# A change to a kernel

A Trainium2 kernel in raw Bass. Each change is traced through the code before it is run; then its result is given, and at the end why.

## The kernel

This version passes the check below. Parts that the changes do not touch are left out, as marked.

~~~python
from contextlib import ExitStack
import concourse.bass as bass
from concourse import mybir
ALU = mybir.AluOpType
ACT = mybir.ActivationFunctionType
AX = mybir.AxisListType
F32 = mybir.dt.float32
BF16 = mybir.dt.bfloat16
I32 = mybir.dt.int32
U32 = mybir.dt.uint32
ds = bass.ds
SP, PE = mybir.EngineType.SP, mybir.EngineType.PE
P = 128
MASKED = -1e30
EPS = 1e-5
SATURATED = 16.6355
UNROLL = 4
def bass_adaln_attention_moe(nc, x, wq, wk, wv, wo, gate_w, w_gate, w_up, w_down, ws_gate, ws_up,
                             ws_down, cond, w_mod, out):
    B, T, D = x.shape
    NE, _, M = w_gate.shape
    H, SINKS, WINDOW = 16, 4, 128
    DH = D // H
    SCALE = DH ** -0.5
    TOPK, ROUTE_SCALE = 2, 2.5
    C = D // P
    CH = H // C
    HG = H // 4
    TPB = T // P
    TILES = B * TPB
    GROUP = 4
    GPB = TPB // GROUP
    CAP = B * T // P + 1
    MAX_TILES = (B * T * TOPK - NE) // P + NE
    MAX_TILES += -MAX_TILES % UNROLL
    MIN_TILES = B * T * TOPK // P
    SURE = MIN_TILES + UNROLL
    SPARE = SURE + 2 * UNROLL - MIN_TILES
    TABLE = MAX_TILES + UNROLL
    ROWS = (NE * CAP + SPARE) * P
    NB = B * SINKS
    DA = DH + 1
    DX = D + 2
    NPAD = NE + SPARE
    HALVES = B * GPB
    SEG = HALVES * NE
    PER_HALF = GROUP * P * TOPK // P
    ROUND = 2.0 ** 23
    NR = NE + 2 * M
    assert WINDOW == P and D == 2 * P and M == P and H * SINKS == 64
    with ExitStack() as ctx:
        def sb(name, shape, dt=F32):
            return ctx.enter_context(nc.sbuf_tensor(name, shape, dt))
        def sem(name):
            return ctx.enter_context(nc.semaphore(name))
        slots = nc.dram_tensor("slots", (ROWS, DX), F32, kind="Internal").ap()
        ys = nc.dram_tensor("ys", (TOPK * B * T + NPAD * P, D), F32, kind="Internal").ap()
        mod_rows_out = nc.dram_tensor("mod_rows_out", (B, 4 * D), F32, kind="Internal").ap()
        bank = [ctx.enter_context(nc.psum_tensor(f"bank{i}", [P, 512], F32)) for i in range(8)]
# ... lines 60 to 99 left out
        GA, SB_, CB, GB = range(4)
        NORMED = slice(0, 2), slice(2, TPB - 1), slice(TPB - 1, TPB)
# ... lines 102 to 104 left out
        def norm_no(b, n):
            return norms.index(f"{n}{b}") + 1
        PT_BANK = 6, 6, 4, 6, 5
# ... lines 108 to 178 left out
        seg_end = table_mem[3][:, 0:SEG]
# ... lines 180 to 185 left out
        n_fours = sb("n_fours", [1, 2])
        silu_first = sb("silu_first", [1, 1])
        tab = sb("tab", [1, 2 * TABLE], I32)
        misc = sb("misc", [1, NE + 1], I32)
# ... lines 190 to 193 left out
        PAIR = 2
        PAIRS = TILES // PAIR
        AHEAD = 2 * (HALVES - 2)
        got_mem = [h_flat[:, n * 1024:(n + 1) * 1024] for n in range(2)]
        got_mem += [wmod_flat[:, n * 1024:(n + 1) * 1024] for n in range(3)] + [pt_flat[:, 1024:2048]]
        RING = len(got_mem)
        got_mem = [got_mem[p % RING] for p in range(AHEAD)]
        got_mem += [w_gu[:, n * 1024:(n + 1) * 1024] for n in range(PAIRS - AHEAD)]
        got_pair = [m.rearrange("p (t n d) -> p t n d", t=PAIR, n=TOPK) for m in got_mem]
        LAG = 2 * UNROLL
        def half_loaded(h):
            return (h + 1) * PER_HALF + NE
        def weigh_at(t):
            d, odd = divmod(t - half_loaded(0) - LAG - 2, 2)
            return d if d >= 0 and not odd and d < TILES else None
        def first_bank(d):
            return bank[4] if d < HEAD else bank[d % 2]
        HEAD = sum(weigh_at(t) is not None for t in range(SURE))
        names = """
# ... lines 213 to 221 left out
        rank_read slots_ready
        cnt_ps seg_ready seg_ps tb tables waited_apart e_ready part_ready both_ready gated_ready out_ready saved
        """.split()
        S = {n: sem(n) for n in names}
        ld_x = [sem(f"ld_x{b}") for b in range(B)]
# ... lines 227 to 230 left out
            y_out""".split()]
        scattered = [sem(f"scattered{j}") for j in range(0, TPB, 2)]
        got_in = [sem(f"got_in{r}") for r in range(RING)]
        got_last = ld_x[0:PAIR]
        def got(d, n):
            return got_pair[d // PAIR][:, d % PAIR, n, :]
        def xcols(t):
            return xs[:, ds(t * D, D)]
        def mbc(b, kind, n=1):
            return mod_bc[:, ds(b * (4 * D) + kind * D, n * D)]
        class Chain:
            def __init__(self, eng, s, i=0, per=0, at=0):
                self.eng, self.s, self.i, self.per, self.n = eng, s, i, per, at
            def done(self, ins, alone=False):
                ins.then_inc(self.s, 1)
                self.n += 1
                wait = wait_apart if alone else type(self.eng).wait_ge
                wait(self.eng, self.s, self.i * self.per + self.n)
        def wait_apart(eng, s, value):
            eng.wait_ge(s, value)
            if not isinstance(value, int):
                eng.sem_inc(S["waited_apart"], 1)
        def row_col(t):
            return t if t < SURE - 1 else SURE + t % UNROLL
        def pad_rows(j):
            return pads[:, 2 * j:2 * j + DX]
        def pad_experts(eng, engine, first):
            rows = nc.values_load_multi_w_load_instructions(
                misc[0:1, first:first + NE // 2], (engine,), min_val=0, max_val=ROWS - P,
                skip_runtime_bounds_check_because="a count of at most all tokens, on its expert's first row")[1]
            for j, row in enumerate(rows):
                eng.dma_start(slots[ds(row, P), :], pad_rows(first + j)).then_inc(S["pad_dmas"], 16)
        def tile_count(eng):
            last4 = eng.value_load(misc[0:1, NE:NE + 1], min_val=SURE // UNROLL,
                                   max_val=MAX_TILES // UNROLL - 1)
            return last4, eng.snap(last4 + 1)
        def table(engine, first, n, top):
            return nc.values_load_multi_w_load_instructions(
                tab[0:1, ds(first, n)], (engine,), min_val=0, max_val=top,
                skip_runtime_bounds_check_because="the experts' numbers and tiles are clamped where the table is made")[1]
        block = ctx.enter_context(nc.Block())
        @block.sync
        def _(sp):
# ... lines 274 to 284 left out
            for b in range(B):
                dst = xs[:, b * TPB * D:(b + 1) * TPB * D].rearrange("p (j d) -> p j d", d=D)
                sp.dma_start(dst, x[b].rearrange("(j p) d -> p j d", p=P)).then_inc(ld_x[b], 16)
                if b == 0:
                    sp.dma_start(w_route[:, :, NE:NE + M], chunks(ws_gate)).then_inc(S["ld_ws"], 16)
# ... lines 290 to 298 left out
            for b in range(B):
                sp.wait_ge(ld_x[b], 16)
                j = b * TPB + TPB - 2
                sp.dma_start(xs[P - SINKS:P, j * D:(j + 1) * D],
# ... lines 303 to 311 left out
            for s in range(SPARE):
                r = (NE * CAP + s) * P
                sp.dma_start(slots[r:r + P, :], pad_rows(NE + s)).then_inc(S["pad_dmas"], 16)
            sp.wait_ge(S["tables"], 1)
            pad_experts(sp, SP, 0)
            sp.wait_ge(S["tables"], 2)
            last4, fours = tile_count(sp)
            sp.wait_ge(S["pad_dmas"], 16 * (SPARE + NE))
            for s in scattered:
                sp.wait_ge(s, 2 * 16 * TOPK * B)
            def load(row, k):
                sp.dma_start(xt[:, k, :], slots[ds(row, P), :]).then_inc(xt_in[k], 16)
            def load_rows(p):
                t = p * PAIR
                sp.dma_start(got_pair[p], ys[t * TOPK * P:(t + PAIR) * TOPK * P, :]
                             .rearrange("(t p n) d -> p t n d", t=PAIR, n=TOPK)).then_inc(got_in[p % RING], 16)
            def save(t, n):
                sp.wait_ge(S["out_ready"], t + n)
                b, j = divmod(t, TPB)
                sp.dma_start(out[b, j * P:(j + n) * P, :].rearrange("(t p) d -> p t d", p=P),
                             xs[:, t * D:(t + n) * D].rearrange("p (t d) -> p t d", d=D)).then_inc(S["saved"], 16)
            def half_done(h):
                for k in range(UNROLL):
                    sp.wait_ge(y_out[k], half_loaded(h) // UNROLL * 16)
            for t in range(SURE + UNROLL):
                k, n = t % UNROLL, t // UNROLL
                if k == 0:
                    rows = table(SP, TABLE + t, UNROLL, ROWS - P)
                if n > 0:
                    sp.wait_ge(ex_tr_ps[k], n)
                    sp.wait_ge(row_ready[k], n)
                load(rows[k], k)
                h, at = divmod(t - half_loaded(0) - LAG, PER_HALF)
                if 0 <= h < HALVES - 3 and at < 2:
                    if at == 0:
                        half_done(h)
                    load_rows(2 * h + at)
                h = h - 2
                if h >= 0 and at == 0:
                    save(h * GROUP, GROUP)
            h = HALVES - 3
            half_done(h)
            load_rows(2 * h)
            load_rows(2 * h + 1)
            with sp.Fori(SURE // UNROLL, fours) as u:
                rows = table(SP, u * UNROLL + TABLE + UNROLL, UNROLL, ROWS - P)
                n = sp.snap(u + 1)
                for k in range(UNROLL):
                    wait_apart(sp, ex_tr_ps[k], n)
                    wait_apart(sp, row_ready[k], n)
                    load(rows[k], k)
            for k in range(UNROLL):
                wait_apart(sp, y_out[k], fours * 16)
                wait_apart(sp, xt_in[k], fours * 16 + 16)
            for p in range(AHEAD, PAIRS - 1):
                load_rows(p)
            p = PAIRS - 1
            for i in range(PAIR):
                t = p * PAIR + i
                sp.dma_start(got_pair[p][:, i], ys[t * TOPK * P:(t + 1) * TOPK * P, :]
                             .rearrange("(p n) d -> p n d", n=TOPK)).then_inc(got_last[i], 16)
            for t in range(HALVES // 2 * GROUP - GROUP, TILES - GROUP, GROUP):
                save(t, GROUP)
            for t in range(TILES - GROUP, TILES):
                save(t, 1)
            sp.wait_ge(S["saved"], 16 * (HALVES - 1 + GROUP))
        @block.gpsimd
        def _(pool):
            c = Chain(pool, S["const"])
# ... lines 381 to 433 left out
            def rsqrt(b, n, r):
                pool.wait_ge(S["ln_veps"], norm_no(b, n))
                pool.tensor_tensor(rstd[:, r], veps[:, r], minus_half[:, r], ALU.pow).then_inc(S["ln_rstd"], 1)
            def scatter(j):
                for k in range(TOPK):
                    pool.indirect_dma_start(
                        out=slots, out_offset=bass.IndirectOffsetOnAxis(ap=slot_i[:, k, j:j + 1], axis=0),
                        in_=h_sb[:, j, :], in_offset=None).then_inc(scattered[j // 2], 16)
            def norms_ahead(b):
                pool.wait_ge(S["ln_veps"], norm_no(b, "a"))
                pool.tensor_tensor(at_rs[:, 1:2], at_rs[:, 0:1], minus_half[:, 0:1], ALU.pow)\
                    .then_inc(S["ln_rstd"], 1)
                rsqrt(b, 0, NORMED[0])
# ... lines 447 to 468 left out
            pool.wait_ge(S["slots_ready"], B * GPB)
            for j in range(GROUP, TPB):
                scatter(j)
            pool.wait_ge(S["tables"], 2)
            last4, fours = tile_count(pool)
            def put(col, k):
                pool.indirect_dma_start(out=ys, out_offset=bass.IndirectOffsetOnAxis(ap=row_i[:, col:col + 1], axis=0),
                                        in_=y_sb[:, k, :], in_offset=None).then_inc(y_out[k], 16)
            def add_out(d):
                pool.wait_ge(S["gated_ready"], d + 1)
                pool.tensor_tensor(xcols(d), xcols(d), got(d, 0), ALU.add).then_inc(S["out_ready"], 1)
# ... lines 480 to 482 left out
                d = weigh_at(t - 2)
                if d is not None:
                    add_out(d)
            with pool.Fori(SURE // UNROLL, fours) as u:
                n = pool.snap(u + 1)
                for k in range(UNROLL):
                    wait_apart(pool, ex_y_sb[k], n)
# ... lines 490 to 493 left out
        def _(act):
# ... lines 495 to 512 left out
            def tanh(b, j):
                act.wait_ge(S["gu_ps"], b * TPB + j)
                act.activation(sg[:, (j - 1) % UNROLL, :], bank[1][:, NE:NE + M], ACT.Tanh, scale=0.5)\
                    .then_inc(S["tanh_ready"], 1)
            def act_copy(b, j):
                act.wait_ge(S["aps_ready"], b * TPB + j - 1)
                copy(act_t[:, (j - 2) % UNROLL, :], bank[2][:, 0:P]).then_inc(S["act_t_sb"], 1)
            def h_copy(b, j):
                act.wait_ge(S["tr_ps"], b * TPB + j + 1)
                copy(ht[:, j % UNROLL, :, :].rearrange("p c n -> p (c n)"), bank[0][:, 0:D]).then_inc(S["tr_sb"], 1)
            def at_exp(b, g):
                act.wait_ge(S["at_sub"], b * (HG + 1) + g + 1)
                if g == HG:
                    act.activation(p_sink[:], p_sink[:], ACT.Exp, scale=SCALE).then_inc(S["at_exp"], 1)
                    return
                for i in range(4):
                    h = 4 * g + i
                    last = act.activation(p_win[:, h, :], bank[4 + g % 2][:, i * P:(i + 1) * P], ACT.Exp, scale=SCALE,
                                          bias=less_max[:, h:h + 1])
                last.then_inc(S["at_exp"], 1)
            def at_probs(b, g):
                act.wait_ge(S["at_pt"], b * (HG + 1) + g + 1)
                if g < HG:
                    copy(pt_win[:, 4 * g:4 * g + 4, :].rearrange("p h n -> p (h n)"), bank[PT_BANK[g]][:])\
                        .then_inc(S["at_pts"], 1)
                else:
                    copy(pt_sink[:], bank[PT_BANK[g]][0:H * SINKS, 0:P]).then_inc(S["at_pts"], 1)
            def second_keys(b, heads):
                for i in heads:
                    last = act.activation(kt_bd[:, 1, i, :], bank[4][:, 2 * P:3 * P], ACT.Copy,
                                          scale=own_rows[:, i:i + 1])
                if i == CH - 1:
                    last.then_inc(S["at_qs"], 1)
# ... lines 546 to 594 left out
            act_copy(B, 1)
            act.wait_ge(S["tables"], 1)
            pad_experts(act, mybir.EngineType.Activation, NE // 2)
            act.activation(e_neg[:], val_all[:].rearrange("p k t -> p (k t)"), ACT.Exp, scale=-1.0)\
                .then_inc(S["e_ready"], 1)
            act.activation(silu_first[:], ones_row[0:1, 0:1], ACT.Silu)
            act.wait_ge(S["tables"], 2)
            last4, fours = tile_count(act)
            def ex_h(k, n):
                act.wait_ge(ex_tr_ps[k], n)
                copy(ht[:, k, :, :].rearrange("p c n -> p (c n)"), bank[k % 2][:, 0:D]).then_inc(ex_ht[k], 1)
            def ex_weights(k, e):
                copy(w_now[:, k % 2, :, :], w_gu[:].rearrange("p (c n) -> p c n", c=C)[:, :, ds(e, 2 * M)])\
                    .then_inc(ex_w[k], 1)
            def ex_s(k, n):
                act.wait_ge(ex_gu_ps[k], n)
                act.activation(sg[:, k, :], bank[2 + k % 2][:, 0:P], ACT.Silu).then_inc(ex_silu[k], 1)
            def weigh(d):
                p, i = divmod(d, PAIR)
                if p < PAIRS - 1:
                    act.wait_ge(got_in[p % RING], 16 * (p // RING + 1))
                else:
                    act.wait_ge(got_last[i], 2 * 16)
                if d > 0:
                    act.wait_ge(S["both_ready"], d if d < HEAD else d - 1)
                act.activation(first_bank(d)[:, 0:D], got(d, 0), ACT.Copy, scale=w_tok[:, d:d + 1])\
                    .then_inc(S["part_ready"], 1)
            act.wait_ge(S["ld_exp"], 16 * (2 * C + 1))
            ACTE = mybir.EngineType.Activation
# ... lines 624 to 626 left out
            for t in range(SURE):
                k, n = t % UNROLL, t // UNROLL + 1
                if k == UNROLL - 1:
                    e = table(ACTE, t + 1, UNROLL, (NE - 1) * 2 * M)
                ex_weights((k + 1) % UNROLL, e[(k + 1) % UNROLL])
                ex_h((k + 1) % UNROLL, n if k < UNROLL - 1 else n + 1)
                ex_s(k, n)
                d = weigh_at(t)
                if d is not None:
                    weigh(d)
            with act.Fori(SURE // UNROLL, fours) as u:
                e = table(ACTE, u * UNROLL + 1, UNROLL, (NE - 1) * 2 * M)
                n = act.snap(u + 1)
                for k in range(UNROLL - 1):
                    ex_weights(k + 1, e[k])
                    ex_h(k + 1, n)
                    ex_s(k, n)
                ex_weights(0, e[UNROLL - 1])
                ex_h(0, n + 1)
                ex_s(UNROLL - 1, n)
            wait_apart(act, ex_ht[0], fours + 1)
            for d in range(HEAD, TILES):
                weigh(d)
        @block.tensor
        def _(pe):
            mm = nc.tensor.matmul
            def transpose(o, i):
                n = i.shape[0]
                return nc.tensor.transpose(o, i, ident[0:n, 0:n])
            def at_tr(b):
                pe.wait_ge(S["at_xn"], b + 1)
                for k in range(C):
                    last = transpose(bank[7][:, k * P:(k + 1) * P], at_xn_sb[:, k * P:(k + 1) * P])
                last.then_inc(S["at_xnt"], 1)
# ... lines 661 to 738 left out
            def at_qkv(b):
                pe.wait_ge(S["at_h"], b * C + C)
                for w, c, o, s in ((wk_sb, 0, bank[5][:, 0:P], "at_k"), (wq_sb, 0, bank[4][:, 0:P], None),
                                   (wq_sb, 1, bank[4][:, P:2 * P], None), (wk_sb, 1, bank[4][:, 2 * P:3 * P], "at_q")):
                    for k in range(C):
                        last = mm(o, w[:, k, c * P:(c + 1) * P], at_ht[:, k, :], start=(k == 0), stop=(k == C - 1))
                    if s:
                        last.then_inc(S[s], 1)
                for k in range(C):
                    last = mm(bank[6][:, 0:D], at_ht[:, k, :], wv_sb[:, k, :], start=(k == 0), stop=(k == C - 1))
                last.then_inc(S["at_v"], 1)
            def at_sinks(b):
                pe.wait_ge(S["at_qs"], b * 2 + 1)
                for c in range(C):
                    last = mm(bank[7][:, c * CH * SINKS:(c + 1) * CH * SINKS], qt[:, c, :],
                              sink_kt[:, c, :, ds(b * SINKS, SINKS)], start=True, stop=True)
                last.then_inc(S["at_log"], 1)
            def at_logits(b, g):
                o = bank[4 + g % 2][:]
                if g >= 2:
                    pe.wait_ge(S["at_exp"], b * (HG + 1) + g - 1)
                if g == 0:
                    pe.wait_ge(S["at_ks"], b + 1)
                    pe.wait_ge(S["at_qs"], b * 2 + 2)
                mm(o, ident_b[:], causal_b[:].unsqueeze(1).to_broadcast([P, 4, P]), start=True, stop=False,
                   skip_group_check=True)
                c, i = divmod(4 * g, CH)
                mm(o, qt[:, c, :], kt_bd[:, c, i:i + 4, :].rearrange("p i n -> p (i n)"), start=False, stop=True,
                   skip_group_check=True).then_inc(S["at_log"], 1)
            def at_probs_t(b, g):
                (wait_apart if g == HG else type(pe).wait_ge)(pe, S["at_exp"], b * (HG + 1) + g + 1)
                if g in (1, 3):
                    pe.wait_ge(S["at_pts"], b * (HG + 1) + (g + 1) // 2)
                if g == HG:
                    transpose(bank[PT_BANK[g]][0:H * SINKS, 0:P], p_sink[:].rearrange("q h k -> q (h k)"))\
                        .then_inc(S["at_pt"], 1)
                    return
                for i in range(4):
                    last = transpose(bank[PT_BANK[g]][:, i * P:(i + 1) * P], p_win[:, 4 * g + i, :])
                last.then_inc(S["at_pt"], 1)
            def at_values(b):
                wait_apart(pe, S["at_pts"], b * (HG + 1) + HG + 1)
                mm(bank[7][:, 0:H * DA], pt_sink[:], sink_v[:, ds(b * (H * DA), H * DA)], start=True, stop=False,
                   skip_group_check=True)
                for h in range(H):
                    last = mm(bank[7][:, h * DA:(h + 1) * DA], pt_win[:, h, :], v_aug[:, h, :], start=False,
                              stop=(h == H - 1), skip_group_check=True)
                last.then_inc(S["at_o"], 1)
            def at_out_t(b):
                pe.wait_ge(S["at_on"], b + 1)
                for k in range(C):
                    last = transpose(bank[6][:, k * P:(k + 1) * P],
                                     o_n[:].rearrange("q h s -> q (h s)")[:, k * P:(k + 1) * P])
                last.then_inc(S["at_ot"], 1)
            def at_project(b):
                pe.wait_ge(S["at_ots"], b + 1)
                for k in range(C):
                    last = mm(bank[5][:, 0:D], o_t[:, k, :], wo_sb[:, k, :], start=(k == 0), stop=(k == C - 1))
                last.then_inc(S["at_out"], 1)
            def tr(b, j):
                pe.wait_ge(S["h_ready"], b * TPB + j + 1)
                for k in range(C):
                    last = transpose(bank[0][:, k * P:(k + 1) * P], h_sb[:, j, k * P:(k + 1) * P])
                last.then_inc(S["tr_ps"], 1)
            def gate_up(b, j, first=False):
                pe.wait_ge(S["tr_sb"], b * TPB + j)
                if not first or j >= 2:
                    pe.wait_ge(S["act_ready"], b * TPB + j - 1)
                    pe.wait_ge(S["lg_ready"], b * TPB + j - 1)
                for k in range(C):
                    last = mm(bank[1][:, 0:NR], ht[:, (j - 1) % UNROLL, k, :], w_route[:, k, :],
                              start=(k == 0), stop=(k == C - 1))
                last.then_inc(S["gu_ps"], 1)
            def act_tr(b, j, first=False):
                pe.wait_ge(S["act_ready"], b * TPB + j - 1)
                if not first or j >= 3:
                    pe.wait_ge(S["act_t_sb"], b * TPB + j - 2)
                transpose(bank[2][:, 0:P], act_sb[:, (j - 2) % UNROLL, :]).then_inc(S["aps_ready"], 1)
            def down(b, j, first=False):
                pe.wait_ge(S["act_t_sb"], b * TPB + j - 2)
                if j == 3:
                    pe.wait_ge(S["wsd_ready"], b + 1)
                if not first or j >= 4:
                    pe.wait_ge(S["y_added"], b * TPB + j - 3)
                if j == 2 or j == GROUP + 2:
                    pe.wait_ge(S["rank_read"], b * GPB + j // GROUP)
                mm(bank[3][:, 0:D], act_t[:, (j - 3) % UNROLL, :], wsd_gated[:], start=True, stop=True)\
                    .then_inc(S["y_ps"], 1)
# ... lines 827 to 905 left out
            pe.wait_ge(S["rt_ch"], RT_CH * GPB * B - AFTER_COUNTED)
            mm(bank[0][:, 0:SEG], ones_b[:], counted_b[:, 1:, :].rearrange("p l e -> p (l e)"), start=True, stop=True)\
                .then_inc(S["cnt_ps"], 1)
            down(B, 2)
            pe.wait_ge(S["seg_ready"], 1)
            mm(bank[4][:, 0:2 * P], ones_b[:], seg_diag[:].rearrange("p n t -> p (n t)"), start=True, stop=True)\
                .then_inc(S["seg_ps"], 1)
            pe.wait_ge(S["tables"], 2)
            pe.wait_ge(S["ld_exp"], 16 * (2 * C + 1))
            last4, fours = tile_count(pe)
            def ex_tr(k, n):
                pe.wait_ge(xt_in[k], n * 16)
                for c in range(C):
                    last = transpose(bank[k % 2][:, c * P:(c + 1) * P], xt[:, k, c * P:(c + 1) * P])
                last.then_inc(ex_tr_ps[k], 1)
            def ex_gu(k, n):
                pe.wait_ge(ex_ht[k], n)
                for half in range(2):
                    for c in range(C):
                        last = mm(bank[2 + k % 2][:, half * P:(half + 1) * P],
                                  w_now[:, k % 2, c, half * M:(half + 1) * M],
                                  ht[:, k, c, :], start=(c == 0), stop=(c == C - 1))
                last.then_inc(ex_gu_ps[k], 1)
            def ex_dn(k, e, n):
                pe.wait_ge(ex_act_sb[k], n)
                mm(bank[6 + k % 2][:, 0:D], act_t[:, k, :], w_dn[:, ds(e, D)], start=True, stop=True)\
                    .then_inc(ex_y_ps[k], 1)
            e = table(PE, 0, UNROLL, (NE - 1) * 2 * M)
            ex_tr(0, 1)
            for t in range(SURE):
                k, n = t % UNROLL, t // UNROLL + 1
                ex_tr((k + 1) % UNROLL, n if k < UNROLL - 1 else n + 1)
                if t == 1:
                    pe.wait_ge(S["y_added"], TILES)
                ex_gu(k, n)
                if t >= 1:
                    ex_dn((k - 1) % UNROLL, e[(k - 1) % UNROLL], n if k >= 1 else n - 1)
                if k == 0 and t > 0:
                    e = table(PE, t, UNROLL, (NE - 1) * 2 * M)
            with pe.Fori(SURE // UNROLL, fours) as u:
                e = table(PE, u * UNROLL - 1, UNROLL + 1, (NE - 1) * 2 * M)
                n = pe.snap(u + 1)
                for k in range(UNROLL):
                    ex_tr((k + 1) % UNROLL, n if k < UNROLL - 1 else n + 1)
                    ex_gu(k, n)
                    ex_dn((k - 1) % UNROLL, e[k], n if k >= 1 else u)
            e = table(PE, last4 * UNROLL + UNROLL - 1, 1, (NE - 1) * 2 * M)
            ex_dn(UNROLL - 1, e[0], fours)
        @block.vector
        def _(dve):
# ... lines 956 to 958 left out
            def at_norm(b, at):
                at.done(v.bn_stats(at_stats[:], xcols(b * TPB + TPB - 1)), alone=True)
                at.done(v.bn_aggr(at_mv[:], at_stats[:]))
                v.tensor_scalar(at_rs[:, 0:1], at_mv[:, 1:2], EPS, None, ALU.add).then_inc(S["ln_veps"], 1)
            def at_xn(b):
                dve.wait_ge(S["ln_rstd"], norm_no(b, "a"))
                v.tensor_scalar(at_xn_sb[:], xcols(b * TPB + TPB - 1), at_mv[:, 0:1], at_rs[:, 1:2], ALU.subtract,
                                ALU.mult).then_inc(S["at_xn"], 1)
            def at_modulate(b):
                dve.wait_ge(S["at_xnt"], b + 1)
                for k in range(C):
                    v.tensor_scalar(at_ht[:, k, :], bank[7][:, k * P:(k + 1) * P],
                                    mod_col[:, ds(b + (C + k) * B, 1)], mod_col[:, ds(b + k * B, 1)],
                                    ALU.mult, ALU.add).then_inc(S["at_h"], 1)
            def at_keys(b):
                dve.wait_ge(S["at_k"], b + 1)
                v.tensor_tensor(kt_bd[:, 0, :, :], bank[5][:, 0:P].unsqueeze(1).to_broadcast([P, CH, P]),
                                own_rows[:].unsqueeze(2).to_broadcast([P, CH, P]), ALU.mult).then_inc(S["at_ks"], 1)
            def at_sink_max(b, at):
                dve.wait_ge(S["at_log"], b * (HG + 1) + 1)
                at.done(v.tensor_reduce(m_sink[:], ls, AX.X, ALU.max))
            def at_less_max(b, g, at):
                dve.wait_ge(S["at_log"], b * (HG + 1) + g + 2)
                hs = slice(4 * g, 4 * g + 4)
                at.done(v.tensor_reduce(m_win[:, hs], lws[g], AX.X, ALU.max))
                at.done(v.tensor_tensor(m_all[:, hs], m_win[:, hs], m_sink[:, hs], ALU.max))
                v.tensor_scalar(less_max[:, hs], m_all[:, hs], -SCALE, None, ALU.mult).then_inc(S["at_sub"], 1)
            def at_sinks_less_max(b):
                v.tensor_tensor(p_sink[:], ls, m_all[:].unsqueeze(2).to_broadcast([P, H, SINKS]), ALU.subtract)\
                    .then_inc(S["at_sub"], 1)
            def at_normalise(b, at):
                dve.wait_ge(S["at_o"], b + 1)
                ob = bank[7][:, 0:H * DA].rearrange("q (h s) -> q h s", h=H)
                at.done(v.reciprocal(rden[:], ob[:, :, DH]))
                v.tensor_tensor(o_n[:], ob[:, :, 0:DH], rden[:].unsqueeze(2).to_broadcast([P, H, DH]), ALU.mult)\
                    .then_inc(S["at_on"], 1)
            def at_add(b, at):
                dve.wait_ge(S["at_out"], b + 1)
                at.done(v.tensor_tensor(o_g[:], bank[5][:, 0:D], mbc(b, GA), ALU.mult))
                tail = xcols(b * TPB + TPB - 1)
                v.tensor_tensor(tail, tail, o_g[:], ALU.add).then_inc(S["at_x"], 1)
            def norm_stats(b, n, ln):
                r = range(TPB)[NORMED[n]]
                for j in r:
                    v.bn_stats(st[:, j, :], xcols(b * TPB + j)).then_inc(S["ln_ch"], 1)
                    ln.n += 1
                dve.wait_ge(S["ln_ch"], ln.n)
                for j in r:
                    v.bn_aggr(mv[:, j, :], st[:, j, :]).then_inc(S["ln_ch"], 1)
                    ln.n += 1
                dve.wait_ge(S["ln_ch"], ln.n)
                v.tensor_scalar(veps[:, NORMED[n]], mv[:, NORMED[n], 1], EPS, None, ALU.add)\
                    .then_inc(S["ln_veps"], 1)
            def h_tile(b, j, first):
                dve.wait_ge(S["ln_rstd"], norm_no(b, 0 if j < 2 else 1 if j < TPB - 1 else 2))
                v.scalar_tensor_tensor(centred[:, j % 2, :], xcols(b * TPB + j), mv[:, j, 0:1], mbc(b, CB),
                                       ALU.subtract, ALU.mult).then_inc(S["h_cent"], 1)
                if not first:
                    dve.wait_ge(scattered[j // 2], b * (2 * 16 * TOPK))
                wait_apart(dve, S["h_cent"], b * TPB + j + 1)
                v.scalar_tensor_tensor(h_sb[:, j, 0:D], centred[:, j % 2, :], rstd[:, j:j + 1], mbc(b, SB_),
                                       ALU.mult, ALU.add).then_inc(S["h_ready"], 1)
            def activation(b, j):
                k = (j - 1) % TPB
                dve.wait_ge(S["tanh_ready"], b * TPB + j)
                v.scalar_tensor_tensor(act_sb[:, k % UNROLL, :], sg[:, k % UNROLL, :], 1.0, bank[1][:, NE + M:NR],
                                       ALU.add, ALU.mult).then_inc(S["act_ch"], 1)
                v.tensor_scalar(logit[:, k, :], bank[1][:, 0:NE], SATURATED, None, ALU.min)\
                    .then_inc(S["lg_ready"], 1)
                wait_apart(dve, S["act_ch"], b * TPB + j)
                v.scalar_tensor_tensor(act_sb[:, k % UNROLL, :], bank[1][:, NE:NE + M], 0.5,
                                       act_sb[:, k % UNROLL, :], ALU.mult, ALU.mult).then_inc(S["act_ready"], 1)
                wait_apart(dve, S["lg_ready"], b * TPB + j)
                v.max(top_v[:, k, :], logit[:, k, :]).then_inc(S["top_ch"], 1)
                wait_apart(dve, S["top_ch"], b * (2 * TPB) + 2 * j - 1)
                v.max_index(top_i[:, k, :], top_v[:, k, :], logit[:, k, :]).then_inc(S["top_ch"], 1)
            def add_y(b, j):
                dve.wait_ge(S["y_ps"], b * TPB + j - 2)
                x = xcols(b * TPB + j - 3)
                v.tensor_tensor(x, x, bank[3][:, 0:D], ALU.add).then_inc(S["y_added"], 1)
# ... lines 1039 to 1061 left out
                def count():
                    rt.done(v.tensor_tensor(counted_b[:, half + 1, :], counted_b[:, half, :], mask_sum[:], ALU.add))
# ... lines 1064 to 1072 left out
            def placed(b, j, rt):
                g = 1 if j == 1 else 0
                dve.wait_ge(S["rank_read"], b * GPB + 1 - g)
                for n in range(TOPK):
                    rt.done(v.tensor_tensor(at_place[:, n, :, :], place[:], hot[:, n, :, :], ALU.mult))
                rt.done(v.tensor_reduce(slot_f[:], at_place[:], AX.X, ALU.add))
                r = slice(g * GROUP, (g + 1) * GROUP)
                v.tensor_copy(slot_i[:, :, r], slot_f[:]).then_inc(S["slots_ready"], 1)
# ... lines 1081 to 1166 left out
            for b in range(B):
# ... lines 1168 to 1202 left out
                if b + 1 < B:
                    dve.wait_ge(ld_x[b + 1], 16)
                    at_norm(b + 1, at)
                    norm_stats(b + 1, 0, ln)
# ... lines 1207 to 1237 left out
            v.tensor_tensor(misc[:, 0:NE], bank[0][0:1, SEG - NE:SEG], expert_row[0:1, :], ALU.add)\
                .then_inc(S["tables"], 1)
            v.memset(seg_k[:, 0:NE], 0.0).then_inc(S["tb"], 1)
            tb.n += 1
# ... lines 1242 to 1245 left out
            tb.done(v.tensor_tensor_scan(seg_end, ones_row[:], seg_n, 0.0, ALU.mult, ALU.add))
            v.tensor_scalar(seg_at[:, SEG:], seg_end[:, SEG - 1:], -1.0, None, ALU.mult).then_inc(S["tb"], 1)
            tb.n += 1
            tb.done(v.tensor_tensor(seg_at[:, 0:SEG], seg_k[:, NE:], seg_end, ALU.subtract))
# ... lines 1250 to 1255 left out
            v.tensor_copy(seg_val[:, 0:1], seg_sum[:, 0:1]).then_inc(S["tb"], 1)
            tb.n += 1
            tb.done(v.scalar_tensor_tensor(seg_val[:, 1:2], seg_sum[:, 1:2], tile_no[:], seg_at[:, 0:1], ALU.add,
                                           ALU.add))
            v.tensor_tensor(seg_diag[:], ident[:].unsqueeze(1).to_broadcast([P, 2, P]),
                            seg_val[:].unsqueeze(2).to_broadcast([P, 2, P]), ALU.mult).then_inc(S["seg_ready"], 1)
            tb.done(v.tensor_scalar(n_fours[:, 0:1], seg_end[0:1, SEG - 1:], 1.0 / UNROLL, -2.5 / UNROLL, ALU.mult,
                                    ALU.add))
            tb.done(v.tensor_scalar(n_fours[:, 1:2], n_fours[:, 0:1], ROUND, None, ALU.add))
            tb.done(v.tensor_scalar(misc[:, NE:NE + 1], n_fours[:, 1:2], -ROUND, float(SURE // UNROLL), ALU.add,
                                    ALU.max))
            add_y(B, 1)
            dve.wait_ge(S["seg_ps"], 1)
            tb.done(v.tensor_copy(tile_e[:], bank[4][:, 0:TABLE]))
            v.tensor_scalar(tab[:, 0:TABLE], bank[4][0:1, 0:TABLE], NE - 1.0, 2.0 * M, ALU.min, ALU.mult)\
# ... lines 1271 to 1273 left out
                                           bank[4][0:1, P:P + TABLE], ALU.mult, ALU.add))
            v.tensor_scalar(tab[:, TABLE:2 * TABLE], seg_n[0:1, 0:TABLE], float(P), None, ALU.mult)\
                .then_inc(S["tables"], 1)
            add_y(B, 2)
            def token_weights():
                dve.wait_ge(S["e_ready"], 1)
                sc = score[:].rearrange("p k t -> p (k t)")
                tb.done(v.tensor_scalar(e_neg[:], e_neg[:], 1.0, None, ALU.add))
                tb.done(v.reciprocal(sc, e_neg[:]))
                tb.done(v.tensor_tensor(total[:], score[:, 0, :], score[:, 1, :], ALU.add))
                tb.done(v.tensor_scalar(total[:], total[:], 1e-20, None, ALU.add))
                tb.done(v.reciprocal(total[:], total[:]))
                for n in range(TOPK):
                    tb.done(v.scalar_tensor_tensor(w_tok[:, n * TILES:(n + 1) * TILES], score[:, n, :], ROUTE_SCALE,
                                                  total[:], ALU.mult, ALU.mult))
            dve.wait_ge(S["tables"], 2)
            last4, fours = tile_count(dve)
            def ex_act(k, n):
                dve.wait_ge(ex_silu[k], n)
                v.tensor_tensor(act_t[:, k, :], bank[2 + k % 2][:, P:2 * P], sg[:, k, :], ALU.mult)\
                    .then_inc(ex_act_sb[k], 1)
            def ex_y(k, n, stored):
                dve.wait_ge(ex_y_ps[k], n)
                if stored is not None:
                    dve.wait_ge(y_out[k], stored * 16)
                v.tensor_copy(y_sb[:, k, :], bank[6 + k % 2][:, 0:D]).then_inc(ex_y_sb[k], 1)
            def rows(t, col, k, n):
                dve.wait_ge(xt_in[k], n * 16)
                v.scalar_tensor_tensor(row_i[:, col:col + 1], xt[:, k, D + 1:DX], tile_e[:, ds(t, 1)],
                                       xt[:, k, D:D + 1], ALU.not_equal, ALU.add).then_inc(row_ready[k], 1)
            def both(d):
                dve.wait_ge(S["part_ready"], d + 1)
                v.scalar_tensor_tensor(bank[5][:, d % 2 * D:(d % 2 + 1) * D], got(d, 1), w_tok[:, d + TILES:d + TILES + 1],
                                       first_bank(d)[:, 0:D], ALU.mult, ALU.add).then_inc(S["both_ready"], 1)
            def gated(d):
                dve.wait_ge(S["both_ready"], d + 1)
                v.tensor_tensor(got(d, 0), bank[5][:, d % 2 * D:(d % 2 + 1) * D], mbc(d // TPB, GB), ALU.mult)\
                    .then_inc(S["gated_ready"], 1)
# ... lines 1312 to 1321 left out
                    gated(weigh_at(t - 1))
                if t == UNROLL:
                    token_weights()
            with dve.Fori(SURE // UNROLL, fours) as u:
                n = dve.snap(u + 1)
                for k in range(UNROLL):
                    ex_y((k - 2) % UNROLL, n if k >= 2 else u, u if k >= 2 else u - 1)
                    ex_act(k, n)
                    before = (k - 1) % UNROLL
                    wait_apart(dve, y_out[before], (u if k > 0 else u - 1) * 16)
                    rows(u * UNROLL + k - 1, row_col(SURE + before), before, n if k > 0 else u)
            ex_y(UNROLL - 2, fours, last4)
            wait_apart(dve, y_out[UNROLL - 1], last4 * 16)
            rows(last4 * UNROLL + UNROLL - 1, row_col(SURE + UNROLL - 1), UNROLL - 1, fours)
            ex_y(UNROLL - 1, fours, last4)
# ... lines 1337 to 1339 left out
N_CONST = 32
RT_CH = 11
AFTER_COUNTED = 3
_INS = ["L0_attn_x", "L0_attn_Wq", "L0_attn_Wk", "L0_attn_Wv", "L0_attn_Wo", "L0_ffn_gate_w", "L0_ffn_w_gate",
        "L0_ffn_w_up", "L0_ffn_w_down", "L0_ffn_ws_gate", "L0_ffn_ws_up", "L0_ffn_ws_down", "L0_c", "L0_wmod"]
_OUTS = [((4, 1024, 256), "float32")]
def kernel(**inputs):
# ... lines 1347 to 1352 left out
    for name in _INS:
        a = _np.ascontiguousarray(inputs[name])
        arrays[f"in_{name}_dram"] = a
        args.append(nc.dram_tensor(f"in_{name}_dram", a.shape, _mybir.dt.from_np(a.dtype), kind="ExternalInput").ap())
    for i, (shape, dtype) in enumerate(_OUTS):
        dt = _mybir.dt.from_np(_np.dtype(dtype))
        args.append(nc.dram_tensor(f"out_{i}_dram", shape, dt, kind="ExternalOutput").ap())
# ... lines 1360 to 1364 left out
~~~

## The check

Each version is built for the chip and then run in the instruction-level simulator with its race detector on. The run must end, and the outputs must be finite and agree with the reference within bounds. A version can fail by a data race, a semaphore race, a deadlock, NaN or inf, wrong values, a read of memory that it has not written, or a refusal by the build. The simulator fills memory that was never written with NaN and refuses most reads of bytes that still belong to an earlier tile. The race detector takes semaphore waits and drains, with what follows from them, as order. Queue order serves between TensorE's matmuls and transposes, except in the row-tile case below; on another engine it does not order a compute instruction's write after an earlier compute instruction's read, whatever the distance. It also counts as data races, when nothing orders them, two engines on one PSUM bank and 32-partition quadrant, reads included; two matmuls from different row tiles of one tiling mode into one bank and quadrant; and two Pool instructions in which different Q7 cores both read or both write the same 16 partitions, the cores being counted from each operand's start partition. A wait on an engine's compute instruction covers its earlier compute instructions. Most reads of SBUF or PSUM bytes last written under another tensor's name are refused, padding included.

## Change 1, to the kernel above

~~~diff
--- before.py
+++ after.py
@@ -206,6 +206,7 @@
         def weigh_at(t):
             d, odd = divmod(t - half_loaded(0) - LAG - 2, 2)
             return d if d >= 0 and not odd and d < TILES else None
+        KEEP = half_loaded(0) + 2 * LAG + UNROLL
         def first_bank(d):
             return bank[4] if d < HEAD else bank[d % 2]
         HEAD = sum(weigh_at(t) is not None for t in range(SURE))
@@ -231,7 +232,10 @@
             y_out""".split()]
         scattered = [sem(f"scattered{j}") for j in range(0, TPB, 2)]
         got_in = [sem(f"got_in{r}") for r in range(RING)]
-        got_last = ld_x[0:PAIR]
+        def got_sem(p):
+            if p < AHEAD + 2:
+                return got_in[p % RING], 16 * PAIR * (p // RING + 1)
+            return ld_x[p - AHEAD - 2], 16 + 16 * PAIR
         def got(d, n):
             return got_pair[d // PAIR][:, d % PAIR, n, :]
         def xcols(t):
@@ -261,6 +265,7 @@
             for j, row in enumerate(rows):
                 eng.dma_start(slots[ds(row, P), :], pad_rows(first + j)).then_inc(S["pad_dmas"], 16)
         def tile_count(eng):
+            eng.wait_ge(S["tables"], 3)
             last4 = eng.value_load(misc[0:1, NE:NE + 1], min_val=SURE // UNROLL,
                                    max_val=MAX_TILES // UNROLL - 1)
             return last4, eng.snap(last4 + 1)
@@ -315,16 +320,12 @@
             sp.wait_ge(S["tables"], 1)
             pad_experts(sp, SP, 0)
             sp.wait_ge(S["tables"], 2)
-            last4, fours = tile_count(sp)
-            sp.wait_ge(S["pad_dmas"], 16 * (SPARE + NE))
-            for s in scattered:
-                sp.wait_ge(s, 2 * 16 * TOPK * B)
             def load(row, k):
                 sp.dma_start(xt[:, k, :], slots[ds(row, P), :]).then_inc(xt_in[k], 16)
-            def load_rows(p):
-                t = p * PAIR
-                sp.dma_start(got_pair[p], ys[t * TOPK * P:(t + PAIR) * TOPK * P, :]
-                             .rearrange("(t p n) d -> p t n d", t=PAIR, n=TOPK)).then_inc(got_in[p % RING], 16)
+            def load_rows(d):
+                p, i = divmod(d, PAIR)
+                sp.dma_start(got_pair[p][:, i], ys[d * TOPK * P:(d + 1) * TOPK * P, :]
+                             .rearrange("(p n) d -> p n d", n=TOPK)).then_inc(got_sem(p)[0], 16)
             def save(t, n):
                 sp.wait_ge(S["out_ready"], t + n)
                 b, j = divmod(t, TPB)
@@ -333,48 +334,52 @@
             def half_done(h):
                 for k in range(UNROLL):
                     sp.wait_ge(y_out[k], half_loaded(h) // UNROLL * 16)
-            for t in range(SURE + UNROLL):
+            loaded = kept = 0
+            for t in range(SURE):
                 k, n = t % UNROLL, t // UNROLL
                 if k == 0:
                     rows = table(SP, TABLE + t, UNROLL, ROWS - P)
+                if t == 0:
+                    sp.wait_ge(S["pad_dmas"], 16 * (SPARE + NE))
+                    for s in scattered:
+                        sp.wait_ge(s, 2 * 16 * TOPK * B)
                 if n > 0:
                     sp.wait_ge(ex_tr_ps[k], n)
                     sp.wait_ge(row_ready[k], n)
                 load(rows[k], k)
-                h, at = divmod(t - half_loaded(0) - LAG, PER_HALF)
-                if 0 <= h < HALVES - 3 and at < 2:
-                    if at == 0:
-                        half_done(h)
-                    load_rows(2 * h + at)
-                h = h - 2
-                if h >= 0 and at == 0:
-                    save(h * GROUP, GROUP)
-            h = HALVES - 3
-            half_done(h)
-            load_rows(2 * h)
-            load_rows(2 * h + 1)
+                if weigh_at(t + 1) is not None:
+                    if loaded % GROUP == 0:
+                        half_done(loaded // GROUP)
+                    load_rows(loaded)
+                    loaded += 1
+                if t >= KEEP and (t - KEEP) % 2 == 0:
+                    save(kept, 1)
+                    kept += 1
+                if t == SURE - UNROLL:
+                    last4, fours = tile_count(sp)
             with sp.Fori(SURE // UNROLL, fours) as u:
-                rows = table(SP, u * UNROLL + TABLE + UNROLL, UNROLL, ROWS - P)
-                n = sp.snap(u + 1)
+                rows = table(SP, u * UNROLL + TABLE, UNROLL, ROWS - P)
                 for k in range(UNROLL):
-                    wait_apart(sp, ex_tr_ps[k], n)
-                    wait_apart(sp, row_ready[k], n)
+                    wait_apart(sp, ex_tr_ps[k], u)
+                    wait_apart(sp, row_ready[k], u)
                     load(rows[k], k)
+            for d in range(loaded, AHEAD * PAIR):
+                if d % GROUP == 0:
+                    half_done(d // GROUP)
+                load_rows(d)
+            for t in range(kept, loaded // GROUP * GROUP):
+                save(t, 1)
+                kept += 1
             for k in range(UNROLL):
                 wait_apart(sp, y_out[k], fours * 16)
-                wait_apart(sp, xt_in[k], fours * 16 + 16)
-            for p in range(AHEAD, PAIRS - 1):
-                load_rows(p)
-            p = PAIRS - 1
-            for i in range(PAIR):
-                t = p * PAIR + i
-                sp.dma_start(got_pair[p][:, i], ys[t * TOPK * P:(t + 1) * TOPK * P, :]
-                             .rearrange("(p n) d -> p n d", n=TOPK)).then_inc(got_last[i], 16)
-            for t in range(HALVES // 2 * GROUP - GROUP, TILES - GROUP, GROUP):
-                save(t, GROUP)
+                wait_apart(sp, xt_in[k], fours * 16)
+            for d in range(AHEAD * PAIR, TILES):
+                load_rows(d)
+            for t in range(kept, TILES - GROUP, PAIR):
+                save(t, PAIR)
             for t in range(TILES - GROUP, TILES):
                 save(t, 1)
-            sp.wait_ge(S["saved"], 16 * (HALVES - 1 + GROUP))
+            sp.wait_ge(S["saved"], 16 * (kept + (TILES - GROUP - kept) // PAIR + GROUP))
         @block.gpsimd
         def _(pool):
             c = Chain(pool, S["const"])
@@ -469,8 +474,6 @@
             pool.wait_ge(S["slots_ready"], B * GPB)
             for j in range(GROUP, TPB):
                 scatter(j)
-            pool.wait_ge(S["tables"], 2)
-            last4, fours = tile_count(pool)
             def put(col, k):
                 pool.indirect_dma_start(out=ys, out_offset=bass.IndirectOffsetOnAxis(ap=row_i[:, col:col + 1], axis=0),
                                         in_=y_sb[:, k, :], in_offset=None).then_inc(y_out[k], 16)
@@ -483,6 +486,8 @@
                 d = weigh_at(t - 2)
                 if d is not None:
                     add_out(d)
+                if t == SURE - UNROLL:
+                    last4, fours = tile_count(pool)
             with pool.Fori(SURE // UNROLL, fours) as u:
                 n = pool.snap(u + 1)
                 for k in range(UNROLL):
@@ -599,7 +604,6 @@
                 .then_inc(S["e_ready"], 1)
             act.activation(silu_first[:], ones_row[0:1, 0:1], ACT.Silu)
             act.wait_ge(S["tables"], 2)
-            last4, fours = tile_count(act)
             def ex_h(k, n):
                 act.wait_ge(ex_tr_ps[k], n)
                 copy(ht[:, k, :, :].rearrange("p c n -> p (c n)"), bank[k % 2][:, 0:D]).then_inc(ex_ht[k], 1)
@@ -610,11 +614,7 @@
                 act.wait_ge(ex_gu_ps[k], n)
                 act.activation(sg[:, k, :], bank[2 + k % 2][:, 0:P], ACT.Silu).then_inc(ex_silu[k], 1)
             def weigh(d):
-                p, i = divmod(d, PAIR)
-                if p < PAIRS - 1:
-                    act.wait_ge(got_in[p % RING], 16 * (p // RING + 1))
-                else:
-                    act.wait_ge(got_last[i], 2 * 16)
+                act.wait_ge(*got_sem(d // PAIR))
                 if d > 0:
                     act.wait_ge(S["both_ready"], d if d < HEAD else d - 1)
                 act.activation(first_bank(d)[:, 0:D], got(d, 0), ACT.Copy, scale=w_tok[:, d:d + 1])\
@@ -629,22 +629,26 @@
                 if k == UNROLL - 1:
                     e = table(ACTE, t + 1, UNROLL, (NE - 1) * 2 * M)
                 ex_weights((k + 1) % UNROLL, e[(k + 1) % UNROLL])
-                ex_h((k + 1) % UNROLL, n if k < UNROLL - 1 else n + 1)
+                if t < SURE - 1:
+                    ex_h((k + 1) % UNROLL, n if k < UNROLL - 1 else n + 1)
                 ex_s(k, n)
                 d = weigh_at(t)
                 if d is not None:
                     weigh(d)
+                if t == SURE - UNROLL:
+                    last4, fours = tile_count(act)
             with act.Fori(SURE // UNROLL, fours) as u:
                 e = table(ACTE, u * UNROLL + 1, UNROLL, (NE - 1) * 2 * M)
                 n = act.snap(u + 1)
+                ex_h(0, n)
                 for k in range(UNROLL - 1):
                     ex_weights(k + 1, e[k])
                     ex_h(k + 1, n)
                     ex_s(k, n)
                 ex_weights(0, e[UNROLL - 1])
-                ex_h(0, n + 1)
                 ex_s(UNROLL - 1, n)
-            wait_apart(act, ex_ht[0], fours + 1)
+            for k in (UNROLL - 2, UNROLL - 1):
+                wait_apart(act, ex_ht[k], fours)
             for d in range(HEAD, TILES):
                 weigh(d)
         @block.tensor
@@ -906,13 +910,12 @@
             pe.wait_ge(S["rt_ch"], RT_CH * GPB * B - AFTER_COUNTED)
             mm(bank[0][:, 0:SEG], ones_b[:], counted_b[:, 1:, :].rearrange("p l e -> p (l e)"), start=True, stop=True)\
                 .then_inc(S["cnt_ps"], 1)
-            down(B, 2)
             pe.wait_ge(S["seg_ready"], 1)
             mm(bank[4][:, 0:2 * P], ones_b[:], seg_diag[:].rearrange("p n t -> p (n t)"), start=True, stop=True)\
                 .then_inc(S["seg_ps"], 1)
+            down(B, 2)
             pe.wait_ge(S["tables"], 2)
             pe.wait_ge(S["ld_exp"], 16 * (2 * C + 1))
-            last4, fours = tile_count(pe)
             def ex_tr(k, n):
                 pe.wait_ge(xt_in[k], n * 16)
                 for c in range(C):
@@ -934,7 +937,8 @@
             ex_tr(0, 1)
             for t in range(SURE):
                 k, n = t % UNROLL, t // UNROLL + 1
-                ex_tr((k + 1) % UNROLL, n if k < UNROLL - 1 else n + 1)
+                if t < SURE - 1:
+                    ex_tr((k + 1) % UNROLL, n if k < UNROLL - 1 else n + 1)
                 if t == 1:
                     pe.wait_ge(S["y_added"], TILES)
                 ex_gu(k, n)
@@ -942,13 +946,19 @@
                     ex_dn((k - 1) % UNROLL, e[(k - 1) % UNROLL], n if k >= 1 else n - 1)
                 if k == 0 and t > 0:
                     e = table(PE, t, UNROLL, (NE - 1) * 2 * M)
+                if t == SURE - UNROLL:
+                    last4, fours = tile_count(pe)
             with pe.Fori(SURE // UNROLL, fours) as u:
                 e = table(PE, u * UNROLL - 1, UNROLL + 1, (NE - 1) * 2 * M)
                 n = pe.snap(u + 1)
+                ex_tr(0, n)
+                ex_dn(UNROLL - 1, e[0], u)
                 for k in range(UNROLL):
-                    ex_tr((k + 1) % UNROLL, n if k < UNROLL - 1 else n + 1)
+                    if k < UNROLL - 1:
+                        ex_tr(k + 1, n)
                     ex_gu(k, n)
-                    ex_dn((k - 1) % UNROLL, e[k], n if k >= 1 else u)
+                    if k >= 1:
+                        ex_dn(k - 1, e[k], n)
             e = table(PE, last4 * UNROLL + UNROLL - 1, 1, (NE - 1) * 2 * M)
             ex_dn(UNROLL - 1, e[0], fours)
         @block.vector
@@ -1259,12 +1269,6 @@
                                            ALU.add))
             v.tensor_tensor(seg_diag[:], ident[:].unsqueeze(1).to_broadcast([P, 2, P]),
                             seg_val[:].unsqueeze(2).to_broadcast([P, 2, P]), ALU.mult).then_inc(S["seg_ready"], 1)
-            tb.done(v.tensor_scalar(n_fours[:, 0:1], seg_end[0:1, SEG - 1:], 1.0 / UNROLL, -2.5 / UNROLL, ALU.mult,
-                                    ALU.add))
-            tb.done(v.tensor_scalar(n_fours[:, 1:2], n_fours[:, 0:1], ROUND, None, ALU.add))
-            tb.done(v.tensor_scalar(misc[:, NE:NE + 1], n_fours[:, 1:2], -ROUND, float(SURE // UNROLL), ALU.add,
-                                    ALU.max))
-            add_y(B, 1)
             dve.wait_ge(S["seg_ps"], 1)
             tb.done(v.tensor_copy(tile_e[:], bank[4][:, 0:TABLE]))
             v.tensor_scalar(tab[:, 0:TABLE], bank[4][0:1, 0:TABLE], NE - 1.0, 2.0 * M, ALU.min, ALU.mult)\
@@ -1274,7 +1278,13 @@
                                            bank[4][0:1, P:P + TABLE], ALU.mult, ALU.add))
             v.tensor_scalar(tab[:, TABLE:2 * TABLE], seg_n[0:1, 0:TABLE], float(P), None, ALU.mult)\
                 .then_inc(S["tables"], 1)
+            add_y(B, 1)
             add_y(B, 2)
+            tb.done(v.tensor_scalar(n_fours[:, 0:1], seg_end[0:1, SEG - 1:], 1.0 / UNROLL, -2.5 / UNROLL, ALU.mult,
+                                    ALU.add))
+            tb.done(v.tensor_scalar(n_fours[:, 1:2], n_fours[:, 0:1], ROUND, None, ALU.add))
+            v.tensor_scalar(misc[:, NE:NE + 1], n_fours[:, 1:2], -ROUND, float(SURE // UNROLL), ALU.add, ALU.max)\
+                .then_inc(S["tables"], 1)
             def token_weights():
                 dve.wait_ge(S["e_ready"], 1)
                 sc = score[:].rearrange("p k t -> p (k t)")
@@ -1286,8 +1296,6 @@
                 for n in range(TOPK):
                     tb.done(v.scalar_tensor_tensor(w_tok[:, n * TILES:(n + 1) * TILES], score[:, n, :], ROUTE_SCALE,
                                                   total[:], ALU.mult, ALU.mult))
-            dve.wait_ge(S["tables"], 2)
-            last4, fours = tile_count(dve)
             def ex_act(k, n):
                 dve.wait_ge(ex_silu[k], n)
                 v.tensor_tensor(act_t[:, k, :], bank[2 + k % 2][:, P:2 * P], sg[:, k, :], ALU.mult)\
@@ -1322,6 +1330,8 @@
                     gated(weigh_at(t - 1))
                 if t == UNROLL:
                     token_weights()
+                if t == SURE - UNROLL:
+                    last4, fours = tile_count(dve)
             with dve.Fori(SURE // UNROLL, fours) as u:
                 n = dve.snap(u + 1)
                 for k in range(UNROLL):
~~~

### Trace

1. Hunks in order.
 - `KEEP` and `got_sem` are added and `got_last` is dropped; `got_in` and `ld_x` now count one increment per tile.
 - `tile_count` waits `tables` >= 3.
 - SP: single-tile `load_rows`, loads of `SURE` tiles only, saves from `KEEP`, `Fori` indices moved down one trip, new tail.
 - Pool and ACT: `tile_count` at `t == SURE - UNROLL`; ACT moves `ex_h(0, ...)` to the trip head and waits `ex_ht[2]`, `ex_ht[3]`.
 - PE: `down(B, 2)` after `seg_ps`; the trip starts with `ex_tr(0, n)`, `ex_dn(3)`.
 - DVE: `add_y(B, 1)` and the `n_fours`/`misc` work move after `tables` 2; the write of `misc[:, NE]` is the third increment.

2. Constants: TILES=32, HALVES=8, PAIRS=16, AHEAD=12, RING=6, SURE=68. NE is not printed, so NE=16 is taken, with NE=8 as a cross-check. Then half_loaded(0)=24, weigh_at gives d at t=34+2d, HEAD=17, KEEP=44.

3. `tables`: all three increments are DVE's. `pad_experts` reads `misc[0:NE]` after 1, `table` reads `tab` after 2, and `tile_count` reads `misc[NE]` after 3. DVE makes the third before its expert loop, and every `tile_count` comes at t=64 or so. No wait precedes its own producer.

4. Could moving `down(B, 2)` lock PE and DVE? It waits `y_added` >= 31, given by `add_y(B, 1)`. DVE now does that after `seg_ps`, and PE issues `seg_ps` before `down(B, 2)`. `add_y(B, 1)` needs `y_ps` >= 31, from the earlier `down(B, 1)`. There is no cycle. Bank 3 is still guarded by `y_added` >= TILES at PE t=1.

5. Is `seg_end` intact when `n_fours` reads it later? `seg_end = table_mem[3][:, 0:SEG]`, and the lines making `table_mem` are left out. Visible writes in between go to `tile_e`, `tab`, `xs` and a hidden output. After `tables` 2, SP may load four `xt` slots and ACT may write `ht` and `w_now` before DVE reads `seg_end`. Nothing printed shows an alias with those; this stays a residual risk.

6. Expert counters. Main loop: `ex_tr` and `ex_h` each cover tiles 0..67, 17 per slot, since the t=67 lookahead is skipped. Trip u=17: SP loads tile 68 after `ex_tr_ps[0]` >= 17 and `row_ready[0]` >= 17. PE `ex_tr(0, 18)` waits `xt_in[0]` >= 288, which matches. Final counts are `fours` for every slot, so `xt_in` >= `fours * 16` and `ex_ht` >= `fours` are both reachable.

7. Does the trip deadlock at slot 3? SP's load of tile 71 needs `row_ready[3]` >= 17, which DVE gives in trip 17, k=0, after `ex_act(0, 18)`. That needs `ex_silu[0]` 18: ACT `ex_h(0)`, `ex_h(1)`, `ex_s(0)`; PE `ex_tr(0)`, `ex_dn(3, 17)`, `ex_tr(1)`, `ex_gu(0)`. These need only the loads of tiles 68 and 69, whose rows 64 and 65 fall in the main loop on the same pattern. PE reaches `ex_tr(3)` at k=2, after that. It closes; the minimum `last4` of 17 also gives at least one trip.

8. PSUM in the trip. `ex_tr(0)` writes bank 0, last read by `ex_h(2)`; PE has waited `ex_ht[2]` in `ex_gu(2)`. `ex_dn(3)` writes bank 7, read by `ex_y(1)`; DVE issues `ex_y(1)` before `ex_act(3)`, whose semaphore `ex_dn(3)` waits. `ex_gu(0)` writes bank 2 after `ex_dn(2)` waited `ex_act_sb[2]`. Different engines on one bank and quadrant collide, as the Trainium skill's PSUM page states, and each pair here has a wait.

9. `w_now`: `ex_weights(0, e[3])` overwrites what `ex_gu(2)` read; `ex_s(2)` waited `ex_gu_ps[2]` earlier on ACT. Its result is read by `ex_gu(0)`, which waits `ex_ht[0]` from a later ACT instruction. Both directions hold.

10. After the ACT loop, `weigh` writes banks 0 and 1. The last ACT reads there are `ex_h(2)` and `ex_h(3)`, which are exactly the two new waits. PE's last transposes into those banks were awaited by those copies.

11. `got_sem`: each of two tiles adds 16. Pair 0 waits 32, pair 6 waits 64, pair 12 waits 96 on `got_in[0]`; pairs 14 and 15 wait 48 on `ld_x[0]`, `ld_x[1]`, already at 16. The DMA page says an intermediate count of DMAs sharing a semaphore tells little; here each wait takes the whole sum, and the next pair on that semaphore is issued only after SP waits that follow ACT's wait through `ex_tr_ps`.

12. Does `weigh(0)` at ACT t=34, needing tile d=1, stall? SP issues d=0 at t=33 and d=1 at t=35. Loading tile 35 needs tile 31 transposed and its row read, before ACT t=34. At the end `weigh(16)`, t=66, needs d=17, issued at SP t=67. For NE=8, HEAD=21 and loaded=22, again covering the partner.

13. Ring reuse: d=12 (SP t=57) overwrites tile 0, which Pool's `add_out(0)` reads. SP saved tiles 0..6 by t=56, so `out_ready` >= 7 is known. After the loop d=18..23 overwrite 6..11; `kept` is 12, so `out_ready` >= 12 covers d=23. The NE=8 case has kept=16.

14. `half_done`: at loaded=0,4,8,12,16 it covers halves 0..4, and d=20 covers half 5. At t=33 it needs tiles 0..23 stored, ten behind the loads. d=24..31 follow all `y_out`, whose last store depends on `ex_s(3)`, after the final ACT read of `w_gu`; the slices of `w_gu` are free.

15. Saves: save(0) at SP t=44 needs `add_out(0)` at Pool t=36. After the loop, saves 12..15 need `out_ready` 16; Pool's main loop reaches `weigh_at(64)` = 15, giving 16 (20 for NE=8). Then (28-16)/2=6 pairs and 4 singles: 16+6+4=26, the `saved` formula. No pair crosses a batch.

16. Removed waits: Pool loses `tables` >= 2, but its stores follow `ex_y_sb`. DVE loses its own `tables` wait, while `tile_e` was awaited by `tb.done` and `tab` is read by engines that keep the wait.

17. Weighing: no fault follows from the printed lines. The riskiest new access is the DMA over a ring buffer in step 13, closed by `sp.wait_ge(S["out_ready"], t + n)`. The residual doubts are the hidden home of `table_mem[3]` and the unprinted main-loop lines. The forecast is a pass.

Verdict before the run: it passes the check (chance of passing: 75 in 100).

### Result

The version passed the check. It also gave the right result on a Trainium2 chip.

## Why change 1 passed

A near version failed with a semaphore race:

~~~text
SemaphoreRace: SP (I-970) increments semaphore 252:got_in3 from 64 to 80 and is not ordered after Activation (I-3062)'s wait for it >= 64, which can be met by SP (I-926) (incremented it to 48), SP (I-927) (incremented it to 64) and also by SP (I-927) (incremented it to 64) and this update: on hardware the wait may pass after either.
~~~

From that version to this one:

~~~diff
--- before.py
+++ after.py
@@ -233,4 +233,8 @@
         scattered = [sem(f"scattered{j}") for j in range(0, TPB, 2)]
         got_in = [sem(f"got_in{r}") for r in range(RING)]
+        def got_sem(p):
+            if p < AHEAD + 2:
+                return got_in[p % RING], 16 * PAIR * (p // RING + 1)
+            return ld_x[p - AHEAD - 2], 16 + 16 * PAIR
         def got(d, n):
             return got_pair[d // PAIR][:, d % PAIR, n, :]
@@ -322,5 +326,5 @@
                 p, i = divmod(d, PAIR)
                 sp.dma_start(got_pair[p][:, i], ys[d * TOPK * P:(d + 1) * TOPK * P, :]
-                             .rearrange("(p n) d -> p n d", n=TOPK)).then_inc(got_in[p % RING], 16)
+                             .rearrange("(p n) d -> p n d", n=TOPK)).then_inc(got_sem(p)[0], 16)
             def save(t, n):
                 sp.wait_ge(S["out_ready"], t + n)
@@ -611,6 +615,5 @@
                 act.activation(sg[:, k, :], bank[2 + k % 2][:, 0:P], ACT.Silu).then_inc(ex_silu[k], 1)
             def weigh(d):
-                p = d // PAIR
-                act.wait_ge(got_in[p % RING], 16 * PAIR * (p // RING + 1))
+                act.wait_ge(*got_sem(d // PAIR))
                 if d > 0:
                     act.wait_ge(S["both_ready"], d if d < HEAD else d - 1)
~~~

The easiest place to break was the reuse of a ring semaphore while ACT may still have to wait on its previous value. With RING 6, pairs 3, 9 and 15 fall on `got_in[3]`. One 16 per tile makes pair 9's target 64.

In the near version pair 15 also incremented `got_in[3]`. The message shows 48 and 64 (likely tiles 18 and 19), then 80 (likely tile 30). Likely the racing wait is `weigh(18)`, which runs in `for d in range(HEAD, TILES)` when HEAD is 17. SP issues `load_rows(30)` after the `y_out` waits, and none of SP's waits follows that late ACT wait or the increments of tiles 18 and 19 that it counts. So tile 30's increment could help meet 64. The Trainium skill's DMA page gives the hazard: two DMAs in flight on one semaphore can pass a wait before the first has landed.

`return ld_x[p - AHEAD - 2], 16 + 16 * PAIR` moves pairs 14 and 15 to `ld_x[0]` and `ld_x[1]`, each at 16 from the x load. Only that pair then raises it to 48. Pairs 12 and 13 may stay on `got_in`: their predecessors' last tiles, 13 and 15, are weighed in the main loop, and SP's `y_out` waits follow from later ACT work. The rule behind the message: an increment that a wait did not count must be ordered after that wait or after the increments that the wait counted.

The trace in hindsight. Step 11 decided it: whole sums per wait, and the next increment issued after the earlier wait. Its targets recount to 32, 64, 96 and 48. One phrase is false for pairs 14 and 15: "SP waits that follow ACT's wait". The printed earlier waits on `ld_x` are SP's and DVE's, for 16. The step did not ask why those pairs leave the ring, and step 17 ranked the buffer overwrite of step 13 above it.

NE in step 2 was a guess; the near message fits 16, since with NE 8 HEAD is 21 and `weigh(18)` falls in the main loop. Steps 5, 6, 7 and 15 leaned on left-out lines; the pass settles, for the simulator, the doubt over `table_mem[3]`, and the separate chip run gave the right result.

To carry over. When DMA increments per semaphore are split or loads move to the tail, check for each reuse that the issuing queue has a wait that follows the consumer's last wait for the previous target, or the increments which that wait counted; consumers left to a loop after the main one may lack it.
